# A change to a kernel

A Trainium2 kernel in raw Bass. Each change is traced through the code before it is run; then its result is given, and at the end why.

## The inputs

From the reference program:

~~~python
kernel_name = 'mk_adaln_ffn_d1_seqx_r8_3f3190'
~~~

The reference program's inputs, by name, type and shape:

~~~text
x: float32 [8, 256, 128]
cond_8: float32 [8, 8]
L0_cond_skill_gate: float32 [8, 128, 512]
L0_cond_skill_up: float32 [8, 128, 512]
L0_cond_skill_down: float32 [8, 512, 128]
L0_cond_shared_gate: float32 [128, 512]
L0_cond_shared_up: float32 [128, 512]
L0_cond_shared_down: float32 [512, 128]
L0_ffn_shared_w1: float32 [256, 128]
L0_ffn_shared_w2: float32 [128, 256]
L0_ffn_expert_w1: float32 [8, 256, 128]
L0_ffn_expert_w2: float32 [8, 128, 256]
L0_ffn_router_w: float32 [8, 128]
L0_ffn_ln_gamma: float32 [128]
L0_ffn_ln_beta: float32 [128]
~~~

## The kernel

This version passes the check below. Parts that the changes do not touch are left out, as marked.

~~~python
from contextlib import ExitStack
import concourse.bass as bass
from concourse import mybir
P = 128
ALU = mybir.AluOpType
ACT = mybir.ActivationFunctionType
F32 = mybir.dt.float32
F16 = mybir.dt.float16
U32 = mybir.dt.uint32
AX = mybir.AxisListType.X
WS = 256.0
LN_EPS = 1e-5
MIN_SCALE = 1e-5
def span(start, size):
    return slice(start, start + size) if isinstance(start, int) else bass.ds(start, size)
def moe_adaln_ffn(nc, x, cond, g_w, u_w, d_w, sg_w, su_w, sd_w, fs1, fs2, fe1, fe2, router, gamma, beta, out):
    B, S, D = x.shape
    E, _, I = g_w.shape
    NE, F, _ = fe1.shape
    assert (B, S, D, E, I, NE, F) == (8, 256, P, 8, 512, 8, 256)
    T = B * S
    BT = 2 * S
    NB = T // BT
    NT = BT // P
    NJ = S // P
    W = 3 * I
    SH = E
    NF = NE + 1
    FC = F // P
    K2 = 2
    F2_DVE = 8
    DOWN_LAG = 3
    SHQ = 2 * B
    NQ = SHQ + 4 * B
    PARTS = [(0, NT), (NT, NT), (2 * NT, NT), (3 * NT, NJ), (3 * NT + NJ, NJ)]
    TT = NB * NT
    X_PIECES = [(0, NJ), (NJ, NJ), (NT, NT), (2 * NT, NT), (3 * NT, NT)]
    X_BY_STEP = {0: 1, 2: 2, 4: 3, 8: 4, 12: 5}
    X_BESIDE = {0: 1, 2: 2, 5: 3, 9: 4}
    SPLIT_PARTS = [[] for _ in range(3)] + [[(k // 3, k % 3) for k in (2 * s, 2 * s + 1)] for s in range(12)] + [[]]
    STATISTICS_AT = [(1, 3), (2, 2), (3, 2)]
    NORM_AT = [(1, 6), (2, 4), (3, 4)]
    FEATURES_AT = [(2, 0), (2, 5), (3, 6)]
    LOGITS_AT = [(2, 1), (2, 6), (3, 7)]
    NG = 2
    G0 = [0, 2 * NT]
    GN = [2 * NT, NT + NJ]
    GP = [2, 4]
    GT = [n + NE - 1 for n in GN]
    DN = TT - NJ
    RUNS = [[3, 3, 2], [3, 3]]
    PIECES = [(0, 0, 3), (0, 3, 6), (0, 6, 8), (1, 8, 10), (1, 10, 12), (1, 12, 13), (1, 13, 14)]
    TILE_UNITS = [(0, 0, 4), (0, 4, 4), (0, 8, 4), (0, 12, 3), (1, 0, 4), (1, 4, 3), (1, 7, 3), (1, 10, 3)]
    assert all(sum(n for g, _, n in TILE_UNITS if g == h) == GT[h] for h in range(NG))
    UNITS = ([("shared", n) for n in range(3)] + [("tiles", j) for j in range(4)] + [("shared", 3)]
             + [("tiles", j) for j in range(4, 8)] + [("dense", d) for d in range(NE // 2)])
    TU = [UNITS.index(("tiles", j)) for j in range(len(TILE_UNITS))]
    LAST_SHARED = UNITS.index(("shared", NB - 1))
    SPLITS = [u for u, (kind, _) in enumerate(UNITS) if kind != "dense"]
    RING = [u for u in SPLITS if u != LAST_SHARED]
    sorted_dram = [nc.dram_tensor(f"sorted_scratch{g}", (GT[g] * P, D), F32, kind="Internal").ap() for g in range(NG)]
    routed_dram = [nc.dram_tensor(f"routed_scratch{g}", (GT[g] * P, D), F32, kind="Internal").ap() for g in range(NG)]
    with ExitStack() as ctx:
        def sb(name, shape, dt=F32):
            return ctx.enter_context(nc.sbuf_tensor(name, shape, dt))
        def sem(name):
            return ctx.enter_context(nc.semaphore(name))
        def group_units(g):
            return [j for j, (h, _, _) in enumerate(TILE_UNITS) if h == g]
# ... lines 70 to 72 left out
        earlier = sb("earlier", [P, P], F16)
# ... lines 74 to 91 left out
        SH_SLOT = 4
        SLOTS = [3, 1, 0, 2, SH_SLOT, 3, 1, 0]
# ... lines 94 to 97 left out
        at = NF * F + NF * F // 2
# ... lines 99 to 129 left out
        shared = sb("shared", [P, T])
# ... lines 131 to 138 left out
        h_all = sb("h_all", [P, T])
# ... lines 140 to 165 left out
        hsT = [sb(f"hsT{r}", [P, BT]) for r in range(2)]
        routed = sb("routed", [P, TT, D])
        def bank(name):
            return ctx.enter_context(nc.psum_tensor(name, [P, 512], F32))
# ... lines 170 to 176 left out
        ps_y = [ps_gate[1], ps_up[1]]
        ps_hT = ps_out
# ... lines 179 to 239 left out
        w2_done = sem("w2_done")
        hs_in = [sem(f"hs_in{j}") for j in range(len(TILE_UNITS))]
        ht_done = sem("ht_done")
        ht_taken = sem("ht_taken")
        hx_hi = sem("hx_hi")
        hx_done = sem("hx_done")
        z_done = sem("z_done")
        silu_done = sem("silu_done")
        y_done = sem("y_done")
        y_taken = sem("y_taken")
        dense_step = sem("dense_step")
        gates_done = sem("gates_done")
        y_stored = [sem(f"y_stored{g}") for g in range(NG)]
        gate_tanh = sem("gate_tanh")
        gstep = sem("gstep")
        prob_done = sem("prob_done")
        out_ready = sem("out_ready")
        out_stored = sem("out_stored")
        block = ctx.enter_context(nc.Block())
        def w_cols(e, part, col):
            return span(e * (2 * W) + (part * W + col), P)
        def raw_cols(slot, part):
            return region[:, span(slot * W + part * I, I)]
        def raw_down(slot):
            return raw_cols(slot, 2).rearrange("p (c d) -> p c d", d=D)
        def w_hi(e, col, size):
            return span(e * (2 * W) + col, size)
        def w_lo(e, col, size):
            return span(e * (2 * W) + (W + col), size)
        def spread(ap, n):
            return ap.unsqueeze(2).broadcast_to([P, ap.shape[1], n])
        def over_rows(ap, n):
            return ap.unsqueeze(1).broadcast_to([P, n, ap.shape[1]])
        def part_cols(part):
            first, tiles = PARTS[part]
            return [(first + t, slice((first + t) % NT * P, ((first + t) % NT + 1) * P)) for t in range(tiles)]
        def c_tile(t):
            return c_sb[:, t % (2 * NT) * P:(t % (2 * NT) + 1) * P]
        def unit_rows(j):
            _, first, tiles = TILE_UNITS[j]
            return slice(first * P, (first + tiles) * P)
        def hx_of(u):
            return hx_last if u == LAST_SHARED or UNITS[u][0] == "dense" else hx16[RING.index(u) % 2]
        def split_no(u):
            return SPLITS.index(u if UNITS[u][0] != "dense" else LAST_SHARED)
        @block.sync
        def _(sp):
            def load_x(n):
                first, tiles = X_PIECES[n]
                b, nb = first // NJ, tiles // NJ
                sp.dma_start(x_tok[:, first * P:(first + tiles) * P].rearrange("p (b r) -> p b r", b=nb),
                             x[b:b + nb].rearrange("b (p j) d -> p b (j d)", j=NJ)).then_inc(x_in[n], 16)
            def load_expert(e):
                slot, done = SLOTS[e], expert_in[e % 2]
                if e >= 2:
                    sp.wait_ge(done, 48 * (e // 2))
                users = [at for at in range(e) if SLOTS[at] == slot]
                if users:
                    sp.wait_ge(wlo_done, users[-1] + 1)
                if slot == SH_SLOT:
                    sp.wait_ge(shared_split, 2)
                sp.dma_start(raw_cols(slot, 0), g_w[e]).then_inc(done, 16)
                sp.dma_start(raw_cols(slot, 1), u_w[e]).then_inc(done, 16)
                sp.dma_start(raw_down(slot), d_w[e].rearrange("(c p) d -> p c d", p=P)).then_inc(done, 16)
# ... lines 304 to 336 left out
            def load_sorted(j):
                g, _, n = TILE_UNITS[j]
                for r, n_run in enumerate(RUNS[g]):
                    sp.wait_ge(scattered[g][r], 16 * n_run)
                sp.dma_start(hs_sb[j][:, 0:n, :],
                             sorted_dram[g][unit_rows(j)].rearrange("(i p) d -> p i d", p=P)).then_inc(hs_in[j], 16)
            def store_routed(j):
                g, _, n = TILE_UNITS[j]
                sp.wait_ge(y_taken, TU[j] + 1)
                sp.dma_start(routed_dram[g][unit_rows(j)].rearrange("(i p) d -> p i d", p=P),
                             y_sb[j][:, 0:n, :]).then_inc(y_stored[g], 16)
# ... lines 348 to 350 left out
            for j in group_units(1):
                load_sorted(j)
            for j in range(len(TILE_UNITS)):
                store_routed(j)
            def store(first, n, ready, count):
                sp.wait_ge(ready, count)
                sp.dma_start(out[first:first + n].rearrange("b (p j) d -> p b (j d)", j=NJ),
                             x_tok[:, first * S:(first + n) * S].rearrange("p (b r) -> p b r", b=n)
                             ).then_inc(out_stored, 16)
            store(0, 3, out_ready, 2)
            store(3, 1, out_ready, 3)
            store(4, 1, out_ready, 4)
            store(B - 1, 1, y_taken, len(UNITS))
            store(5, 1, out_ready, 5)
            store(6, 1, out_ready, 7)
            sp.wait_ge(out_stored, 16 * 6)
        @block.tensor
        def _(pe):
            def gate_up(Q, e):
                half, batch = Q % 2, Q // 2 if Q < SHQ else (Q - SHQ) // 4
                xs = slice(batch * S, (batch + 1) * S)
                for bank_, base, used, done in ((ps_gate[half], 0, gelu_done, gate_done),
                                                (ps_up[half], I, prod_done, gu_done)):
                    if Q >= 2:
# ... lines 375 to 377 left out
                    for m in range(2):
                        col = base + (2 * half + m) * P
                        dst = bank_[:, m * S:(m + 1) * S]
                        pe.matmul(dst, w16[:, w_cols(e, 0, col)], x16[:, 0, xs], start=True, stop=False)
                        pe.matmul(dst, w16[:, w_cols(e, 0, col)], x16[:, 1, xs], start=False, stop=False)
                        last = pe.matmul(dst, w16[:, w_cols(e, 1, col)], x16[:, 0, xs], start=False, stop=True)
                    last.then_inc(done, 1)
            def down_shared(Q):
# ... lines 386 to 397 left out
                last.then_inc(down_done, 1)
            def down(Q, e):
                batch, first, final = (Q - SHQ) // 4, Q % 4 == 0, Q % 4 == 3
                if first:
                    if batch < 2:
                        pe.wait_ge(shared_taken, B + batch - 1)
                    else:
                        pe.wait_ge(out_taken, batch - 1)
                pe.wait_ge(alo_done, Q - SHQ + 1)
                for t in range(NJ):
                    dst = ps_out[batch % 2][:, t * P:(t + 1) * P]
                    for m in range(2):
                        col = 2 * I + (2 * (Q % 2) + m) * P
                        hi, lo = (a16[:, Q % 4, part, m * S + t * P:m * S + (t + 1) * P] for part in range(2))
                        pe.matmul(dst, hi, w16[:, w_cols(e, 0, col)], start=first and t == m == 0, stop=False)
                        pe.matmul(dst, hi, w16[:, w_cols(e, 1, col)], start=False, stop=False)
                        last = pe.matmul(dst, lo, w16[:, w_cols(e, 0, col)], start=False, stop=final and t == m == 1)
                last.then_inc(down_done, 1)
            def x_transpose(n):
                pe.wait_ge(x_in[n], 16)
                if n >= 2:
                    pe.wait_ge(xlo_done, n - 1)
                first, tiles = X_PIECES[n]
                for t in range(tiles):
                    last = pe.transpose(x_bank[n][:, t * P:(t + 1) * P],
                                        x_tok[:, (first + t) * P:(first + t + 1) * P], ident[:, :])
                last.then_inc(xt_done, 1)
            def to_features(part, bank_free, count):
                pe.wait_ge(norm_done, part + 1)
                pe.wait_ge(bank_free, count)
                for t, cols in part_cols(part):
                    last = pe.transpose(ps_b[:, cols], norm[:, t, :], ident[:, :])
                last.then_inc(t2_done, 1)
            def logits(part):
                at = PARTS[part][0] % NT * P
                pe.wait_ge(h_done, part + 1)
                for i, (t, _) in enumerate(part_cols(part)):
                    last = pe.matmul(ps_b[:, at + i * NE:at + (i + 1) * NE], h_all[:, t * P:(t + 1) * P],
                                     routerT[:, :], start=True, stop=True)
                last.then_inc(logits_done, 1)
            def second_weights(k, bank_, bank_free, count):
                pe.wait_ge(bank_free, count)
                for f in range(2 * k, min(2 * k + 2, NF)):
                    if f < F2_DVE:
                        pe.wait_ge(wq_dve, f + 1)
                    else:
                        pe.wait_ge(wq_pool, f - F2_DVE + 1)
                    for c in range(FC):
                        last = pe.transpose(bank_[:, (f % 2) * F + c * P:(f % 2) * F + (c + 1) * P],
                                            f2_raw[:, f * F + c * P:f * F + (c + 1) * P], ident[:, :])
                last.then_inc(w2t_done, 1)
            def ranks(g):
                pe.wait_ge(chosen_done, GP[g])
                wide = (GN[g] + 1) * NE
                picks = chosen_e[g][:, :, :].rearrange("p t e -> p (t e)")
                pe.matmul(ps_b[:, 0:wide], earlier[:, :], picks, start=True, stop=False)
                for s in range(1, GN[g] + 1):
                    last = pe.matmul(ps_b[:, s * NE:wide], ones[:, :], picks[:, 0:wide - s * NE], start=False,
                                     stop=s == GN[g])
                last.then_inc(rank_done, 1)
            def chosen(m):
                at = (m // 2) * 8 + m % 2
                return pe.value_load(top_i[0:1, at:at + 1], min_val=0, max_val=E - 1)
            def warm_up(n):
                for _ in range(n):
                    pe.matmul(ps_out[1][:, 0:2 * P], zeros16[:, 0:P], zeros16[:, :], start=True, stop=True)
# ... lines 464 to 482 left out
            for Q in range(SHQ, NQ):
# ... lines 484 to 506 left out
                else:
                    down(Q - DOWN_LAG, experts[Q - DOWN_LAG])
            def sorted_T(j):
                n = TILE_UNITS[j][2]
                pe.wait_ge(hs_in[j], 16)
                if j >= 2:
                    pe.wait_ge(ht_taken, j - 1)
                else:
                    pe.wait_ge(out_taken, B - 1 + j)
                for t in range(n):
                    last = pe.transpose(ps_hT[j % 2][:, t * P:(t + 1) * P], hs_sb[j][:, t, :], ident[:, :])
                last.then_inc(ht_done, 1)
            tile_experts = {}
            def experts_of(g):
                pe.wait_ge(tiles_ready, g + 1)
                _, tile_experts[g] = nc.values_load_multi_w_load_instructions(
                    tile_e[g][0:1, :], engines=[mybir.EngineType.PE], min_val=1, max_val=NE, bass_reorder=False,
                    skip_runtime_bounds_check_because="tile_tables takes the minimum of a count and NE - 1, and adds 1")
            def tile_expert(j, t):
                g, first, _ = TILE_UNITS[j]
                return tile_experts[g][first + t]
            def first_layer(u):
                kind, at = UNITS[u]
                hx = hx_of(u)
                pe.wait_ge(hx_done, split_no(u) + 1)
                if kind == "shared":
                    pe.wait_ge(tern_in[0], 16 * FC)
                else:
                    pe.wait_ge(tern_in[1], 16 * FC * NE)
                for k in range(2):
                    if u == 0:
                        pe.wait_ge((gelu_done, prod_done)[k], NQ - 1)
                    else:
                        pe.wait_ge(silu_done, 2 * u + k - 1)
                    if kind == "shared":
                        for part in range(2):
                            last = pe.matmul(ps_z[k][:, :], tern1T[:, k * P:(k + 1) * P], hx[:, part, :],
                                             start=part == 0, stop=part == 1)
                    elif kind == "dense":
                        f = 2 * at + k + 1
                        for c in range(FC):
                            for part in range(2):
                                last = pe.matmul(ps_z[k][:, c * S:(c + 1) * S],
                                                 tern1T[:, f * F + c * P:f * F + (c + 1) * P], hx[:, part, S:2 * S],
                                                 start=part == 0, stop=part == 1)
                    else:
                        for t in range(2 * k, min(2 * k + 2, TILE_UNITS[at][2])):
                            for c in range(FC):
                                w = tern1T[:, bass.ds(tile_expert(at, t) * F + c * P, P)]
                                col = (t % 2) * F + c * P
                                for part in range(2):
                                    last = pe.matmul(ps_z[k][:, col:col + P], w, hx[:, part, t * P:(t + 1) * P],
                                                     start=part == 0, stop=part == 1)
                    last.then_inc(z_done, 1)
            def second_layer(u):
                kind, at = UNITS[u]
                pe.wait_ge(w2_done, 1 if kind == "shared" else 5)
                if u < 2:
                    pe.wait_ge((gelu_done, prod_done)[u], NQ)
                else:
                    pe.wait_ge(y_taken, u - 1)
                pe.wait_ge(silu_done, 2 * u + 2)
                for t in range(TILE_UNITS[at][2] if kind == "tiles" else NT):
                    for c in range(FC):
                        if kind == "shared":
                            s = s_sb[(2 * u + c) % 4][:, t * P:(t + 1) * P]
                            w = w2q[:, c * P:(c + 1) * P]
                        elif kind == "dense":
                            s = s_sb[(2 * u + t // NJ) % 4][:, c * S + t % NJ * P:c * S + (t % NJ + 1) * P]
                            f = 2 * at + t // NJ + 1
                            w = w2q[:, f * F + c * P:f * F + (c + 1) * P]
                        else:
                            col = (t % 2) * F + c * P
                            s = s_sb[(2 * u + t // 2) % 4][:, col:col + P]
                            w = w2q[:, bass.ds(tile_expert(at, t) * F + c * P, P)]
                        last = pe.matmul(ps_y[u % 2][:, t * P:(t + 1) * P], s, w, start=c == 0, stop=c == FC - 1)
                last.then_inc(y_done, 1)
            first_layer(0)
            down(NQ - 3, experts[NQ - 3])
            down(NQ - 2, experts[NQ - 2])
            first_layer(1)
            down(NQ - 1, experts[NQ - 1])
            to_features(3, ldif_done, 3)
            sorted_T(0)
            second_layer(0)
            logits(3)
            first_layer(2)
            sorted_T(1)
            ranks(1)
            second_layer(1)
            experts_of(0)
            for u in range(TU[0], len(UNITS)):
                if u == LAST_SHARED:
                    sorted_T(4)
                if u == TU[7] + 1:
                    second_layer(u - 1)
                first_layer(u)
                if u == LAST_SHARED:
                    experts_of(1)
                    sorted_T(5)
                elif u + 2 in TU[2:4] + TU[6:]:
                    sorted_T(TU.index(u + 2))
                if u == TU[1]:
                    to_features(4, slots_ready, 2)
                if u == TU[2]:
                    logits(4)
                if u != TU[7] + 1:
# ... lines 614 to 616 left out
        def _(act):
# ... lines 618 to 623 left out
            def shared_hi(part):
                act.wait_ge(shared_in[part], 16)
                act.activation(w16[:, w_hi(SH, part * I, I)], raw_cols(SH_SLOT, part), ACT.Copy,
                               scale=WS).then_inc(whi_done, 1)
            def x_hi(n):
                act.wait_ge(xt_done, n + 1)
                first, tiles = X_PIECES[n]
                act.activation(x16[:, 0, first * P:(first + tiles) * P], x_bank[n][:, 0:tiles * P],
                               ACT.Copy).then_inc(xhi_done, 1)
            def expert_hi(e, part):
                act.wait_ge(expert_in[e % 2], 48 * (e // 2 + 1))
                act.activation(w16[:, w_hi(e, part * I, I)], raw_cols(SLOTS[e], part), ACT.Copy,
                               scale=WS).then_inc(whi_done, 1)
            def gelu(Q):
                act.wait_ge(gate_done, Q + 1)
                if Q >= 2:
                    act.wait_ge(prod_done, Q - 1)
                act.activation(g_sb[:, Q % 2, :], ps_gate[Q % 2][:, :], ACT.Gelu_apprx_tanh,
                               scale=1.0 / WS).then_inc(gelu_done, 1)
            def act_part_hi(Q):
                act.wait_ge(prod_done, Q + 1)
                act.wait_ge(down_done, Q - 3)
                act.activation(a16[:, Q % 4, 0, :], a_sb[:, Q % 2, :], ACT.Copy).then_inc(ahi_done, 1)
# ... lines 647 to 649 left out
            def take_shared(b):
                act.wait_ge(down_done, 2 * b + 2)
                act.activation(shared[:, b * S:(b + 1) * S], ps_out[b % 2][:, 0:S], ACT.Copy,
                               scale=1.0 / WS).then_inc(shared_taken, 1)
# ... lines 654 to 665 left out
            def abs_sums(f):
                if f >= 1:
                    act.wait_ge(abs_done, f)
                for c in range(FC):
                    act.activation(abs_junk[:, c * P:(c + 1) * P], f1_raw[:, (f * FC + c) * P:(f * FC + c + 1) * P],
                                   ACT.Abs, scale=1.0 / D, accum_out=sums[:, 3 * f + c:3 * f + c + 1])
                act.activation(abs_junk[:, F:2 * F], f2_raw[:, f * F:(f + 1) * F], ACT.Abs, scale=1.0 / F,
                               accum_out=sums[:, 3 * f + FC:3 * f + FC + 1]).then_inc(abs_done, 1)
            def second_weights(k, bank_):
                cols = slice(2 * k * F, min(2 * k + 2, NF) * F)
                act.wait_ge(w2t_done, k + 1)
                act.activation(w2q[:, cols], bank_[:, 0:cols.stop - cols.start], ACT.Copy).then_inc(w2_done, 1)
            def normalise(part):
                act.wait_ge(rstd_done, part + 1)
                for t, _ in part_cols(part):
                    last = act.activation(norm[:, t, :], c_tile(t), ACT.Identity,
                                          bias=shift[:, t % NT:t % NT + 1], scale=rstd[:, t % NT:t % NT + 1])
                last.then_inc(norm_done, 1)
            def features(part):
                first, tiles = PARTS[part]
                act.wait_ge(t2_done, part + 1)
                act.activation(h_all[:, first * P:(first + tiles) * P],
                               ps_b[:, first % NT * P:(first % NT + tiles) * P], ACT.Identity, bias=beta_sb[:, :],
                               scale=gamma_sb[:, :]).then_inc(h_done, 1)
# ... lines 690 to 694 left out
            for Q in range(SHQ, NQ):
# ... lines 696 to 719 left out
                if (i, q) in FEATURES_AT:
                    features(FEATURES_AT.index((i, q)))
            def sorted_features(j):
                n = TILE_UNITS[j][2] * P
                act.wait_ge(ht_done, j + 1)
                if j >= 2:
                    act.wait_ge(hx_done, split_no(TU[j - 2]) + 1)
                act.activation(hsT[j % 2][:, 0:n], ps_hT[j % 2][:, 0:n], ACT.Identity, bias=beta_sb[:, :],
                               scale=gamma_sb[:, :]).then_inc(ht_taken, 1)
            def silu(u):
                kind, at = UNITS[u]
                if u >= 2:
                    act.wait_ge(y_done, u - 1)
                if kind == "tiles":
                    g, first, n = TILE_UNITS[at]
                    act.wait_ge(tile_scales, g + 1)
                for k in range(2):
                    dst = s_sb[(2 * u + k) % 4]
                    act.wait_ge(z_done, 2 * u + k + 1)
                    if kind == "shared":
                        last = act.activation(dst[:, :], ps_z[k][:, :], ACT.Silu, scale=scales[:, k:k + 1])
                    elif kind == "dense":
                        for c in range(FC):
                            f = 2 * at + k + 1
                            last = act.activation(dst[:, c * S:(c + 1) * S], ps_z[k][:, c * S:(c + 1) * S], ACT.Silu,
                                                  scale=scales[:, 3 * f + c:3 * f + c + 1])
                    else:
                        for t in range(2 * k, min(2 * k + 2, n)):
                            for c in range(FC):
                                col = (t % 2) * F + c * P
                                last = act.activation(dst[:, col:col + P], ps_z[k][:, col:col + P], ACT.Silu,
                                                      scale=tile_scale[g][:, c, first + t:first + t + 1])
                    last.then_inc(silu_done, 1)
            act.activation(abs_junk[:, 0:NT], neg_half[:, :], ACT.Silu)
            act.wait_ge(thr_done, NF)
            silu(0)
            act_part_hi(NQ - 1)
            normalise(3)
            features(3)
            sorted_features(0)
            silu(1)
            normalise(4)
            silu(2)
            sorted_features(1)
            for u in range(TU[0], len(UNITS)):
                silu(u)
                if u == TU[1]:
                    features(4)
                if u == TU[5]:
                    act.wait_ge(ldif_done, len(PARTS))
                    act.activation(lth[:, :, :], ldif[:, :, :], ACT.Tanh, scale=0.5).then_inc(gate_tanh, 1)
                if u + 2 in TU[2:]:
                    sorted_features(TU.index(u + 2))
        @block.vector
        def _(dve):
            def weight_lo(e, slot, part):
                return dve.scalar_tensor_tensor(out=w16[:, w_lo(e, part * I, I)], in0=raw_cols(slot, part),
                                                scalar=WS, in1=w16[:, w_hi(e, part * I, I)],
                                                op0=ALU.mult, op1=ALU.subtract)
            def x_lo(n):
                dve.wait_ge(xhi_done, n + 1)
                first, tiles = X_PIECES[n]
                cols = slice(first * P, (first + tiles) * P)
                dve.tensor_tensor(x16[:, 1, cols], x_bank[n][:, 0:tiles * P], x16[:, 0, cols],
                                  ALU.subtract).then_inc(xlo_done, 1)
# ... lines 785 to 790 left out
            def choose_experts(b):
                dve.max(top_v[:, b, :], cond_sb[:, b, :]).then_inc(pick, 1)
                dve.wait_ge(pick, 2 * b + 1)
                dve.max_index(top_i[:, b * 8:(b + 1) * 8], top_v[:, b, :], cond_sb[:, b, :]).then_inc(pick, 1)
            def product(Q, weight):
                dst = a32[:, Q % 4, :] if Q < SHQ else a_sb[:, Q % 2, :]
                dve.wait_ge(gelu_done, Q + 1)
                dve.wait_ge(gu_done, Q + 1)
                if 4 <= Q < SHQ:
                    dve.wait_ge(down_done, Q - 3)
                if Q >= SHQ + 2:
                    dve.wait_ge(alo_done, Q - SHQ - 1)
                dve.scalar_tensor_tensor(out=dst, in0=g_sb[:, Q % 2, :], scalar=weight,
                                         in1=ps_up[Q % 2][:, :], op0=ALU.mult, op1=ALU.mult).then_inc(prod_done, 1)
            def act_part_lo(Q):
                dve.wait_ge(ahi_done, Q - SHQ + 1)
                dve.wait_ge(down_done, Q - 3)
                dve.tensor_tensor(a16[:, Q % 4, 1, :], a_sb[:, Q % 2, :], a16[:, Q % 4, 0, :],
                                  ALU.subtract).then_inc(alo_done, 1)
# ... lines 810 to 832 left out
            def take_batch(b):
                n = b // 2
                dve.wait_ge(down_done, SHQ + 4 * b + 4)
                if n >= 2:
                    dve.wait_ge(norm_done, n - 1)
                dve.scalar_tensor_tensor(out=c_sb[:, b % 4 * S:(b % 4 + 1) * S], in0=ps_out[b % 2][:, 0:S],
                                         scalar=1.0 / (WS * WS), in1=shared[:, b * S:(b + 1) * S],
                                         op0=ALU.mult, op1=ALU.add).then_inc(out_taken, 1)
            def statistics(part):
                first, tiles = PARTS[part]
                cols = slice(first % NT, first % NT + tiles)
                dve.wait_ge(out_taken, (first + tiles) // NJ)
                for t, _ in part_cols(part):
                    last = dve.bn_stats(stats[:, t % NT, :], c_tile(t))
                last.then_inc(stats_done, 1)
                dve.wait_ge(stats_done, 2 * part + 1)
                for t, _ in part_cols(part):
                    last = dve.bn_aggr(mean_var[:, t % NT, :], stats[:, t % NT, :])
                last.then_inc(stats_done, 1)
                dve.wait_ge(stats_done, 2 * part + 2)
                if part >= 1:
                    dve.wait_ge(rstd_done, min(part, 3))
                dve.tensor_scalar(var_e[:, cols], mean_var[:, cols, 1], LN_EPS, None, ALU.add)
                dve.tensor_scalar(neg_mean[:, cols], mean_var[:, cols, 0], -1.0, None, ALU.mult).then_inc(var_done, 1)
            def choose(part):
                first, n = PARTS[part]
                at = first % NT * P
                lg = ps_b[:, at:at + n * NE].rearrange("p (t e) -> p t e", e=NE)
                mine = ldif[:, first:first + n, :]
                if first >= DN:
                    picks = dense_e[:, :, :]
                else:
                    g = int(first >= G0[1])
                    picks = chosen_e[g][:, first - G0[g]:first - G0[g] + n, :]
                dve.wait_ge(logits_done, part + 1)
                dve.tensor_reduce(lmax[:, 0:n], lg, AX, ALU.max).then_inc(lmax_done, 1)
                dve.wait_ge(lmax_done, part + 1)
                dve.tensor_tensor(mine, lg, spread(lmax[:, 0:n], NE), ALU.subtract).then_inc(ldif_done, 1)
                dve.wait_ge(ldif_done, part + 1)
                dve.scalar_tensor_tensor(out=score[:, 0:n, :], in0=mine, scalar=0.0, in1=rank_desc[:, 0:n, :],
                                         op0=ALU.is_ge, op1=ALU.mult).then_inc(score_done, 1)
                dve.wait_ge(score_done, part + 1)
                dve.tensor_reduce(smax[:, 0:n], score[:, 0:n, :], AX, ALU.max).then_inc(smax_done, 1)
                dve.wait_ge(smax_done, part + 1)
                dve.tensor_tensor(picks, score[:, 0:n, :], spread(smax[:, 0:n], NE),
                                  ALU.is_equal).then_inc(chosen_done, 1)
            SS = 10
            def sort(g):
                n = GN[g]
                picks = chosen_e[g][:, 0:n, :]
                rank = ps_b[:, 0:n * NE].rearrange("p (t e) -> p t e", e=NE)
                count = ps_b[:, n * NE:(n + 1) * NE]
                dve.wait_ge(sort_const, 1)
                dve.wait_ge(rank_done, g + 1)
                dve.tensor_tensor(over[:, :, 0:n], spread(count, n), tile_start[:, :, 0:n],
                                  ALU.is_gt).then_inc(sstep, 1)
                dve.wait_ge(sstep, SS * g + 1)
                dve.tensor_reduce(n_tiles[:, :], over[:, :, 0:n], AX, ALU.add).then_inc(sstep, 1)
                dve.wait_ge(sstep, SS * g + 2)
                dve.tensor_tensor(n_below[:, :, :], over_rows(n_tiles[:, :], NE), below_e[:, :, :],
                                  ALU.mult).then_inc(sstep, 1)
                dve.wait_ge(sstep, SS * g + 3)
                dve.tensor_reduce(first_tile[:, :], n_below[:, :, :], AX, ALU.add).then_inc(sstep, 1)
                dve.wait_ge(sstep, SS * g + 4)
                dve.tensor_tensor(end_tile[:, :], first_tile[:, :], n_tiles[:, :], ALU.add)
                dve.scalar_tensor_tensor(out=place[:, 0:n, :], in0=over_rows(first_tile[:, :], n), scalar=float(P),
                                         in1=rank, op0=ALU.mult, op1=ALU.add).then_inc(sstep, 1)
                dve.wait_ge(sstep, SS * g + 5)
                dve.tensor_tensor(place[:, 0:n, :], place[:, 0:n, :], picks, ALU.mult).then_inc(sstep, 1)
                dve.wait_ge(sstep, SS * g + 6)
                dve.tensor_reduce(slot_f[:, 0:n], place[:, 0:n, :], AX, ALU.add).then_inc(sstep, 1)
                dve.wait_ge(sstep, SS * g + 7)
                dve.tensor_scalar(slot_u[g][:, :], slot_f[:, 0:n], 0.0, None, ALU.add).then_inc(slots_ready, 1)
            def tile_tables(g):
                tiles = GT[g]
# ... lines 908 to 917 left out
                dve.wait_ge(thr_done, NF)
                for c in range(FC):
                    last = dve.tensor_tensor(tile_sc[:, c, 0:tiles, :], tile_is[:, 0:tiles, :],
                                             over_rows(of_expert[:, :, c], tiles), ALU.mult)
                last.then_inc(sstep, 1)
                dve.wait_ge(sstep, SS * g + 10)
                for c in range(FC):
                    last = dve.tensor_reduce(tile_scale[g][:, c, :], tile_sc[:, c, 0:tiles, :], AX, ALU.add)
                last.then_inc(tile_scales, 1)
            def split(u):
                kind, at = UNITS[u]
                dst, no = hx_of(u), split_no(u)
                if kind == "shared":
                    n, src = BT, h_all[:, at * BT:(at + 1) * BT]
                    dve.wait_ge(h_done, len(PARTS) if u == LAST_SHARED else at + 1)
                else:
                    n = TILE_UNITS[at][2] * P
                    src = hsT[at % 2][:, 0:n]
                    dve.wait_ge(ht_taken, at + 1)
                if u in RING and RING.index(u) >= 2:
                    dve.wait_ge(z_done, 2 * RING[RING.index(u) - 2] + 2)
                dve.tensor_copy(dst[:, 0, 0:n], src).then_inc(hx_hi, 1)
                dve.wait_ge(hx_hi, no + 1)
                dve.tensor_tensor(dst[:, 1, 0:n], src, dst[:, 0, 0:n], ALU.subtract).then_inc(hx_done, 1)
            def add_shared(u):
                n = UNITS[u][1]
                mine = x_tok[:, n * BT:(n + 1) * BT]
                dve.wait_ge(y_done, u + 1)
                dve.tensor_tensor(mine, ps_y[u % 2][:, :], mine, ALU.add).then_inc(y_taken, 1)
            def take_routed(u):
                j = UNITS[u][1]
                n = TILE_UNITS[j][2]
                dve.wait_ge(y_done, u + 1)
                dve.tensor_copy(y_sb[j][:, 0:n, :].rearrange("p i d -> p (i d)"),
                                ps_y[u % 2][:, 0:n * P]).then_inc(y_taken, 1)
            def add_dense(u):
                d = UNITS[u][1]
                dve.wait_ge(gates_done, 1)
                dve.wait_ge(y_done, u + 1)
                dve.wait_ge(y_taken, u)
                for k in range(2):
                    for t in range(NJ):
                        mine = x_tok[:, (DN + t) * P:(DN + t + 1) * P]
                        y = ps_y[u % 2][:, (k * NJ + t) * P:(k * NJ + t + 1) * P]
                        last = dve.scalar_tensor_tensor(out=mine, in0=y, scalar=gate[:, t, 2 * d + k:2 * d + k + 1],
                                                        in1=mine, op0=ALU.mult, op1=ALU.add)
                    if k == 0:
                        last.then_inc(dense_step, 1)
                        dve.wait_ge(dense_step, d + 1)
                last.then_inc(y_taken, 1)
            def round_second(f):
                two = slice(3 * f + FC, 3 * f + 3)
                f2 = f2_raw[:, f * F:(f + 1) * F]
                dve.wait_ge(thr_done, f + 1)
                for sign, (dst, op) in enumerate(((above2, ALU.is_gt), (below2, ALU.is_lt))):
                    last = dve.tensor_scalar(dst[:, :], f2, halves[:, sign, two], scales[:, two], op, ALU.mult)
                last.then_inc(second_dve, 1)
                dve.wait_ge(second_dve, f + 1)
                dve.tensor_tensor(f2, above2[:, :], below2[:, :], ALU.subtract).then_inc(wq_dve, 1)
                dve.wait_ge(wq_dve, f + 1)
            seconds = [(0, 3), (0, 5), (0, 7), (1, 1), (1, 4), (1, 7), (2, 3), (2, 5)]
            dve.wait_ge(pick, 2 * B + 2)
            for Q in range(SHQ, NQ):
# ... lines 981 to 987 left out
                if (i, q) == (3, 5):
                    split(1)
                if (i, q) in STATISTICS_AT:
                    statistics(STATISTICS_AT.index((i, q)))
                if (i, q) in LOGITS_AT[:2]:
                    choose(LOGITS_AT.index((i, q)))
                if (i, q) == (3, 4):
                    tile_tables(0)
                if (i, q) == (2, 4):
                    split(0)
                if (i, q) == (3, 0):
                    sort(0)
                if q == 6:
                    take_batch(2 * i)
                if (i, q) == (3, 6):
                    statistics(3)
                if (i, q) in seconds:
                    round_second(seconds.index((i, q)))
            def take(u):
                kind, _ = UNITS[u]
                if kind == "tiles":
                    take_routed(u)
                elif kind == "shared":
                    add_shared(u)
                else:
                    add_dense(u)
            act_part_lo(NQ - 1)
            choose(2)
            split(2)
            take_batch(B - 1)
            statistics(4)
            split(TU[0])
            choose(3)
            take(0)
            sort(1)
            split(TU[1])
            take(1)
            take(2)
            def routing():
                dve.wait_ge(gate_tanh, 1)
                dve.tensor_scalar(lden[:, :, :], lth[:, :, :], -1.0, 1.0, ALU.mult, ALU.add).then_inc(gstep, 1)
                dve.wait_ge(gstep, 1)
                dve.reciprocal(lden[:, :, :], lden[:, :, :]).then_inc(gstep, 1)
                dve.wait_ge(gstep, 2)
# ... lines 1032 to 1037 left out
                dve.wait_ge(prob_done, 1)
                dve.wait_ge(chosen_done, len(PARTS))
                dve.tensor_tensor(gate[:, :, :], dense_e[:, :, :], spread(prob[:, DN:TT], NE),
                                  ALU.mult).then_inc(gates_done, 1)
            def finish(k):
                _, first, last_tile = PIECES[k]
                dve.wait_ge(gathered[k], 16 * (last_tile - first))
                for t in range(first, last_tile):
                    mine = x_tok[:, t * P:(t + 1) * P]
                    last = dve.scalar_tensor_tensor(out=mine, in0=routed[:, t, :], scalar=prob[:, t:t + 1], in1=mine,
                                                    op0=ALU.mult, op1=ALU.add)
                last.then_inc(out_ready, 1)
            for u in range(TU[0], len(UNITS)):
                kind, at = UNITS[u]
                if u + 2 in SPLITS:
                    split(u + 2)
                if u == TU[1]:
                    tile_tables(1)
                if u == TU[4]:
                    choose(4)
                if u == TU[6]:
                    routing()
                take(u)
                if kind == "dense" and at == 0:
                    finish(0)
                    finish(1)
                elif kind == "dense" and at < 3:
                    finish(at + 1)
            for k in range(4, len(PIECES)):
                finish(k)
        @block.gpsimd
        def _(pool):
            pool.memset(zeros[:, :], 0.0).then_inc(zeros_done, 1)
            pool.memset(ident[:, :], 0.0).then_inc(const_step, 1)
            pool.wait_ge(const_step, 1)
            pool.affine_select(out=ident[:, :], in_=ident[:, :], compare_op=ALU.not_equal, fill=1.0, base=0,
                               pattern=[[-1, P]], channel_multiplier=1).then_inc(const_step, 1)
            pool.wait_ge(const_step, 2)
# ... lines 1076 to 1097 left out
            def round_first(f):
                all3 = slice(3 * f, 3 * f + 3)
                pool.wait_ge(abs_done, f + 1)
                pool.tensor_scalar(scales[:, all3], sums[:, all3], MIN_SCALE, None, ALU.max).then_inc(tstep, 1)
                pool.wait_ge(tstep, 2 * f + 1)
                for sign in range(2):
# ... lines 1104 to 1116 left out
            def round_second(f):
                two = slice(3 * f + FC, 3 * f + 3)
                f2 = f2_raw[:, f * F:(f + 1) * F]
                for sign, (dst, op) in enumerate(((above2p, ALU.is_gt), (below2p, ALU.is_lt))):
                    last = pool.tensor_scalar(dst[:, :], f2, halves[:, sign, two], scales[:, two], op, ALU.mult)
                last.then_inc(second_pool, 1)
                pool.wait_ge(second_pool, f - F2_DVE + 1)
                pool.tensor_tensor(f2, above2p[:, :], below2p[:, :], ALU.subtract).then_inc(wq_pool, 1)
                pool.wait_ge(wq_pool, f - F2_DVE + 1)
            def deviation(part):
                first, tiles = PARTS[part]
                cols = slice(first % NT, first % NT + tiles)
                pool.wait_ge(var_done, part + 1)
                if part >= 1:
                    pool.wait_ge(norm_done, min(part, 3))
                pool.tensor_tensor(rstd[:, cols], var_e[:, cols], neg_half[:, cols], ALU.pow).then_inc(pow_done, 1)
                pool.wait_ge(pow_done, part + 1)
                pool.tensor_tensor(shift[:, cols], neg_mean[:, cols], rstd[:, cols], ALU.mult).then_inc(rstd_done, 1)
            def scatter(g, r):
                for t in range(sum(RUNS[g][:r]), sum(RUNS[g][:r + 1])):
                    pool.indirect_dma_start(out=sorted_dram[g],
                                            out_offset=bass.IndirectOffsetOnAxis(ap=slot_u[g][:, t:t + 1], axis=0),
                                            in_=norm[:, G0[g] + t, :], in_offset=None).then_inc(scattered[g][r], 16)
            def gather(k):
                g, first, last_tile = PIECES[k]
                pool.wait_ge(y_stored[g], 16 * len(group_units(g)))
                for t in range(first, last_tile):
                    at = t - G0[g]
                    pool.indirect_dma_start(out=routed[:, t, :], out_offset=None, in_=routed_dram[g],
                                            in_offset=bass.IndirectOffsetOnAxis(ap=slot_u[g][:, at:at + 1], axis=0)
                                            ).then_inc(gathered[k], 16)
# ... lines 1148 to 1170 left out
_INS = ["x", "cond_8", "L0_cond_skill_gate", "L0_cond_skill_up", "L0_cond_skill_down", "L0_cond_shared_gate",
        "L0_cond_shared_up", "L0_cond_shared_down", "L0_ffn_shared_w1", "L0_ffn_shared_w2", "L0_ffn_expert_w1",
        "L0_ffn_expert_w2", "L0_ffn_router_w", "L0_ffn_ln_gamma", "L0_ffn_ln_beta"]
def kernel(**inputs):
# ... lines 1175 to 1179 left out
    for name in _INS:
        a = np.ascontiguousarray(inputs[name])
        arrays[f"in_{name}"] = a
        args.append(nc.dram_tensor(f"in_{name}", a.shape, mybir.dt.from_np(a.dtype), kind="ExternalInput").ap())
    out = nc.dram_tensor("out", arrays["in_x"].shape, F32, kind="ExternalOutput").ap()
# ... lines 1185 to 1188 left out
~~~

## The check

Each version is built for the chip and then run in the instruction-level simulator with its race detector on. The run must end, and the outputs must be finite and agree with the reference within bounds. A version can fail by a data race, a semaphore race, a deadlock, NaN or inf, wrong values, a read of memory that it has not written, or a refusal by the build. The simulator fills memory that was never written with NaN and refuses most reads of bytes that still belong to an earlier tile.

## Change 1, to the kernel above

~~~diff
--- before.py
+++ after.py
@@ -246,6 +246,7 @@
         z_done = sem("z_done")
         silu_done = sem("silu_done")
         y_done = sem("y_done")
+        y_half = sem("y_half")
         y_taken = sem("y_taken")
         dense_step = sem("dense_step")
         gates_done = sem("gates_done")
@@ -360,8 +361,8 @@
             store(0, 3, out_ready, 2)
             store(3, 1, out_ready, 3)
             store(4, 1, out_ready, 4)
+            store(5, 1, out_ready, 5)
             store(B - 1, 1, y_taken, len(UNITS))
-            store(5, 1, out_ready, 5)
             store(6, 1, out_ready, 7)
             sp.wait_ge(out_stored, 16 * 6)
         @block.tensor
@@ -558,15 +559,16 @@
                                     last = pe.matmul(ps_z[k][:, col:col + P], w, hx[:, part, t * P:(t + 1) * P],
                                                      start=part == 0, stop=part == 1)
                     last.then_inc(z_done, 1)
-            def second_layer(u):
+            def second_layer(u, tiles=None):
                 kind, at = UNITS[u]
+                n = TILE_UNITS[at][2] if kind == "tiles" else NT
                 pe.wait_ge(w2_done, 1 if kind == "shared" else 5)
                 if u < 2:
                     pe.wait_ge((gelu_done, prod_done)[u], NQ)
                 else:
                     pe.wait_ge(y_taken, u - 1)
                 pe.wait_ge(silu_done, 2 * u + 2)
-                for t in range(TILE_UNITS[at][2] if kind == "tiles" else NT):
+                for t in tiles or range(n):
                     for c in range(FC):
                         if kind == "shared":
                             s = s_sb[(2 * u + c) % 4][:, t * P:(t + 1) * P]
@@ -580,19 +582,22 @@
                             s = s_sb[(2 * u + t // 2) % 4][:, col:col + P]
                             w = w2q[:, bass.ds(tile_expert(at, t) * F + c * P, P)]
                         last = pe.matmul(ps_y[u % 2][:, t * P:(t + 1) * P], s, w, start=c == 0, stop=c == FC - 1)
-                last.then_inc(y_done, 1)
+                    if kind == "dense" and t == NJ - 1:
+                        last.then_inc(y_half, 1)
+                    if t == n - 1:
+                        last.then_inc(y_done, 1)
             first_layer(0)
-            down(NQ - 3, experts[NQ - 3])
-            down(NQ - 2, experts[NQ - 2])
+            for Q in range(NQ - 3, NQ):
+                down(Q, experts[Q])
+            sorted_T(0)
             first_layer(1)
-            down(NQ - 1, experts[NQ - 1])
+            second_layer(0, range(NJ))
             to_features(3, ldif_done, 3)
-            sorted_T(0)
-            second_layer(0)
+            second_layer(0, range(NJ, NT))
             logits(3)
-            first_layer(2)
             sorted_T(1)
             ranks(1)
+            first_layer(2)
             second_layer(1)
             experts_of(0)
             for u in range(TU[0], len(UNITS)):
@@ -750,13 +755,13 @@
                                 last = act.activation(dst[:, col:col + P], ps_z[k][:, col:col + P], ACT.Silu,
                                                       scale=tile_scale[g][:, c, first + t:first + t + 1])
                     last.then_inc(silu_done, 1)
+            act_part_hi(NQ - 1)
             act.activation(abs_junk[:, 0:NT], neg_half[:, :], ACT.Silu)
             act.wait_ge(thr_done, NF)
             silu(0)
-            act_part_hi(NQ - 1)
+            sorted_features(0)
             normalise(3)
             features(3)
-            sorted_features(0)
             silu(1)
             normalise(4)
             silu(2)
@@ -924,21 +929,30 @@
                 for c in range(FC):
                     last = dve.tensor_reduce(tile_scale[g][:, c, :], tile_sc[:, c, 0:tiles, :], AX, ALU.add)
                 last.then_inc(tile_scales, 1)
-            def split(u):
+            def split_source(u):
                 kind, at = UNITS[u]
-                dst, no = hx_of(u), split_no(u)
                 if kind == "shared":
-                    n, src = BT, h_all[:, at * BT:(at + 1) * BT]
+                    return BT, h_all[:, at * BT:(at + 1) * BT]
+                n = TILE_UNITS[at][2] * P
+                return n, hsT[at % 2][:, 0:n]
+            def split_high(u):
+                kind, at = UNITS[u]
+                n, src = split_source(u)
+                if kind == "shared":
                     dve.wait_ge(h_done, len(PARTS) if u == LAST_SHARED else at + 1)
                 else:
-                    n = TILE_UNITS[at][2] * P
-                    src = hsT[at % 2][:, 0:n]
                     dve.wait_ge(ht_taken, at + 1)
                 if u in RING and RING.index(u) >= 2:
                     dve.wait_ge(z_done, 2 * RING[RING.index(u) - 2] + 2)
-                dve.tensor_copy(dst[:, 0, 0:n], src).then_inc(hx_hi, 1)
-                dve.wait_ge(hx_hi, no + 1)
+                dve.tensor_copy(hx_of(u)[:, 0, 0:n], src).then_inc(hx_hi, 1)
+            def split_low(u):
+                n, src = split_source(u)
+                dst = hx_of(u)
+                dve.wait_ge(hx_hi, split_no(u) + 1)
                 dve.tensor_tensor(dst[:, 1, 0:n], src, dst[:, 0, 0:n], ALU.subtract).then_inc(hx_done, 1)
+            def split(u):
+                split_high(u)
+                split_low(u)
             def add_shared(u):
                 n = UNITS[u][1]
                 mine = x_tok[:, n * BT:(n + 1) * BT]
@@ -953,9 +967,12 @@
             def add_dense(u):
                 d = UNITS[u][1]
                 dve.wait_ge(gates_done, 1)
-                dve.wait_ge(y_done, u + 1)
                 dve.wait_ge(y_taken, u)
                 for k in range(2):
+                    if k == 0:
+                        dve.wait_ge(y_half, d + 1)
+                    else:
+                        dve.wait_ge(y_done, u + 1)
                     for t in range(NJ):
                         mine = x_tok[:, (DN + t) * P:(DN + t + 1) * P]
                         y = ps_y[u % 2][:, (k * NJ + t) * P:(k * NJ + t + 1) * P]
@@ -999,8 +1016,6 @@
                     sort(0)
                 if q == 6:
                     take_batch(2 * i)
-                if (i, q) == (3, 6):
-                    statistics(3)
                 if (i, q) in seconds:
                     round_second(seconds.index((i, q)))
             def take(u):
@@ -1012,14 +1027,16 @@
                 else:
                     add_dense(u)
             act_part_lo(NQ - 1)
+            statistics(3)
             choose(2)
             split(2)
             take_batch(B - 1)
             statistics(4)
-            split(TU[0])
             choose(3)
+            split_high(TU[0])
+            sort(1)
+            split_low(TU[0])
             take(0)
-            sort(1)
             split(TU[1])
             take(1)
             take(2)
@@ -1061,9 +1078,12 @@
                 if kind == "dense" and at == 0:
                     finish(0)
                     finish(1)
-                elif kind == "dense" and at < 3:
-                    finish(at + 1)
-            for k in range(4, len(PIECES)):
+                if kind == "dense" and at == 1:
+                    finish(2)
+                    finish(3)
+                if kind == "dense" and at == 2:
+                    finish(4)
+            for k in range(5, len(PIECES)):
                 finish(k)
         @block.gpsimd
         def _(pool):
~~~

### Trace

1. The diff, in order.
 - New semaphore `y_half`.
 - SP: `store(5, 1, out_ready, 5)` moves ahead of the store that waits on `y_taken`.
 - `second_layer(u, tiles=None)` takes a subset of tiles. `y_done` rises at `t == n - 1`, and dense units also raise `y_half` at `t == NJ - 1`. Banks: `ps_y`.
 - PE tail reordered: `down` 45 to 47, `sorted_T(0)`, `first_layer(1)`, half of `second_layer(0)`, `to_features(3)`, the other half, `logits(3)`, `sorted_T(1)`, `ranks(1)`, `first_layer(2)`. Banks: `ps_out`, `ps_b`, `ps_y`, `ps_z`.
 - ACT: `act_part_hi(47)` and `sorted_features(0)` earlier.
 - DVE: `split` cut into high and low; `add_dense` waits on `y_half`; `statistics(3)` leaves the loop; `sort(1)` moves between the halves of a split; `finish` calls shift.

2. Constants: NQ = 48, NT = 4, NJ = 2, TT = 16. Units 0 to 2 are shared, 3 to 6 tiles, 7 shared, 8 to 11 tiles, 12 to 15 dense. `TU` = [3,4,5,6,8,9,10,11], and `RING` omits 7.

3. SP stores. `out_ready` reaches 5 after pieces 0 to 4, which end at tile 12. Store 5 covers batch 5, tiles 10 and 11, so the count covers it. `store(B - 1, ...)` still waits `y_taken` 16, and store 6 waits 7. There are still six stores for `16 * 6`. Could store 5 block a store that something needs? Nothing but the last wait consumes `out_stored`, and `finish(4)` does not wait on a store. Closed.

4. Subsets in `second_layer`. For u = 0 the first call does t = 0, 1 and raises nothing, because `kind` is shared; the second does t = 2, 3 and raises `y_done` to 1. `tiles or range(n)` sees nonempty ranges. Each t opens and closes its own group (`start=c == 0`, `stop=c == FC - 1`), and intervening work goes to `ps_b`. A later start clears bits of the bank but not the data of finished groups, as the PSUM page of the Trainium skill states. For tile units with n = 3, t = 2 is the last, so `y_done` rises once per unit. Closed.

5. PE tail against ACT and DVE: is there a cycle?
 - `first_layer(0)` needs `gelu_done` and `prod_done` 47 and `hx_done` 1 (`split(0)` at (2,4)). `down(47)` needs `alo_done` 32, from `act_part_lo(47)`, which needs `ahi_done` 32. `act_part_hi(47)` now stands before the `thr_done` wait and needs `prod_done` 48 and `down_done` 44, both produced without the tail.
 - `sorted_T(0)` needs `out_taken` 7: `take_batch(6)` at (3,6). It writes `ps_out[0]`; batch 7 uses `ps_out[1]`. Its load needs the group 0 scatters, which follow `sort(0)` at (3,0). The Pool calls are in lines left out, so their interleaving is not seen; even a wait on `var_done` 5 ahead of them would need only `take_batch(7)`, which follows `down(47)`, already ahead on PE.
 - `first_layer(1)` needs `hx_done` 2 and `silu_done` 2, from `silu(0)`, which precedes `sorted_features(0)`.
 - `to_features(3)` needs `norm_done` 4, then `ldif_done` 3. `normalise(3)` follows `sorted_features(0)`; `rstd_done` 4 needs `var_done` 4 from `statistics(3)`, issued before `choose(2)`.
 - `logits(3)` needs `h_done` 4. `sorted_T(1)` needs `out_taken` 8. `ranks(1)` needs `chosen_done` 4, from `choose(3)`, which now precedes `split_high(3)`.
 - `first_layer(2)` needs `hx_done` 3 and `silu_done` 3 and 4, from `silu(1)`, fed by `first_layer(1)`. `silu(2)` then gets `z_done` 6 and `y_done` 1.
 No back edge appears.

6. DVE tail. `statistics(3)` waits `out_taken` 7 and `rstd_done` 3, so reuse of `var_e` columns 0 and 1 waits for Pool. `split_high(3)` waits `ht_taken` 1 and `z_done` 4 (`RING[1]` = 1), which frees `hx16[1]`. `sort(1)` waits `rank_done` 2 and touches no `hx16`. `split_low(3)` waits `hx_hi` 4, and the hx_hi order 0, 1, 2, 3 is kept. `split(4)` waits `ht_taken` 2, from `sorted_features(1)` after `silu(2)`; that chain needs `ranks(1)` but not `take(0)`. `take(2)` needs `second_layer(2)`, whose `y_taken` 1 comes from `take(0)`. Closed.

7. `ps_b` in the tail: `to_features(3)` after `ldif_done` 3, `features(3)` before `logits(3)` by `h_done` 4, `choose(3)` before `ranks(1)` by `chosen_done` 4, and `sort(1)` before `to_features(4, slots_ready, 2)`. Whole-bank ordering holds there.

8. `finish`. Pieces 0 and 1 follow d0, pieces 2 and 3 follow d1, piece 4 follows d2, then 5 and 6: each once. Piece 3 needs `gathered[3]`, which needs the group 1 stores at `y_taken` up to 12; `take(11)` precedes. No cycle.

9. `add_dense` with `y_half`. For u = 12, d = 0, PE runs t = 0, 1 into `ps_gate[1][:, 0:256]`, then `last.then_inc(y_half, 1)`, and goes straight on with t = 2, 3 into columns 256 to 511. DVE at k = 0 does `dve.wait_ge(y_half, d + 1)` and reads `ps_y[u % 2]` columns 0 to 255 as `in0`. Are the bytes ready? Yes: PE writes land in issue order, and the count per unit is exact (d + 1).

10. But what holds DVE's k = 0 read apart from PE's t = 2, 3 writes? The bank is `bank(name)`, [P, 512] F32, which is 2 KiB per partition: exactly one PSUM bank. Both accesses span all 128 partitions, so all four quadrants. Between `y_half` and `y_done` PE executes four more matmuls with no wait on DVE. The removed `dve.wait_ge(y_done, u + 1)` ahead of the loop was the line that kept PE out of the bank; now it stands only at k = 1.

11. Does disjointness of columns help? The Trainium skill's PSUM page says no: a TensorE write and a VectorE read in one bank and quadrant collide even at disjoint columns, without arbitration, and colliding reads mostly return wrong data.

12. Could another wait order them? `dve.wait_ge(y_taken, u)` concerns the preceding unit, which DVE itself finished. `gates_done` is set by DVE's own `routing()` at unit 10. Neither follows t = 3. If DVE is late, PE may already be done, yet nothing enforces that. The same pattern repeats at units 13, 14 and 15, in alternating banks. At k = 1 `y_done` is met, so that half is clean. The next write of that bank waits `y_taken`, so no further clash.

13. Weighing. Stores, splits, tail order and finishes close, with no cycle found. The standing fault is the `y_half` read of `ps_y[u % 2]` beside PE's later writes of the same bank in the dense units. Its byte ranges are disjoint, so it counts only as a bank conflict, which the check lists among data races. The forecast is a data race at the first dense unit; the remaining doubt is whether the detector judges the bank by order or only by actual overlap in time.

Verdict before the run: it fails with a data race (chance of passing: 24 in 100).

### Result

The version failed with a data race.

~~~text
PsumBankConflict: PSUM bank conflict (core 0): DVE READ(ps_gate1) and the earlier PE WRITE(ps_gate1) both use PSUM bank 1, partitions 0-31, and nothing orders them: the earlier instruction is PE instruction #1393 and engine DVE is only synchronized with PE instructions through #1389.
Prior Instruction I-5083 :  PE Matmult out=[dt.float32@ps_gate1_set+384:[[512, 128], [1, 128]]] in=[dt.float32@region_set+640:[[7680, 128], [1, 128]], dt.float32@region_set+5376:[[7680, 128], [1, 128]]] start_tensor_calc=False stop_tensor_calc=True tile_size=(128, 128) tile_position=(0, 0)  update:S[y_done]++1
Current Instruction I-6412 : DVE TensorScalarPtr wait:S[y_half]>=1 out=[dt.float32@x_tok_set+1792:[[2048, 128], [1, 128]]] in=[dt.float32@ps_gate1_set:[[512, 128], [1, 128]], dt.float32@gate_set:[[16, 128], [1, 1]], dt.float32@x_tok_set+1792:[[2048, 128], [1, 128]]] op0=AluOpType.mult reverse0=False op1=AluOpType.add reverse1=False apply_transpose=False is_tensor_scalar_addr=False is_scalar_tensor_tensor=True is_tensor_tensor_scan=False negate_second_output=False 
~~~

## Trying a fix

Step 10 found it: DVE's `y_half` wait synchronizes through PE #1389, while #1393 writes `ps_gate1` at offset 384, four matmuls later. Ordered columns do not order the bank. A separate bank, idle `ps_hT`, for dense tiles 2 and 3 keeps the early half.

~~~diff
--- before.py
+++ after.py
@@ -282,4 +282,6 @@
         def hx_of(u):
             return hx_last if u == LAST_SHARED or UNITS[u][0] == "dense" else hx16[RING.index(u) % 2]
+        def y_bank(u, t):
+            return ps_hT[u % 2] if UNITS[u][0] == "dense" and t >= NJ else ps_y[u % 2]
         def split_no(u):
             return SPLITS.index(u if UNITS[u][0] != "dense" else LAST_SHARED)
@@ -569,4 +571,6 @@
                     pe.wait_ge(y_taken, u - 1)
                 pe.wait_ge(silu_done, 2 * u + 2)
+                if kind == "dense":
+                    pe.wait_ge(ht_taken, len(TILE_UNITS))
                 for t in tiles or range(n):
                     for c in range(FC):
@@ -582,5 +586,5 @@
                             s = s_sb[(2 * u + t // 2) % 4][:, col:col + P]
                             w = w2q[:, bass.ds(tile_expert(at, t) * F + c * P, P)]
-                        last = pe.matmul(ps_y[u % 2][:, t * P:(t + 1) * P], s, w, start=c == 0, stop=c == FC - 1)
+                        last = pe.matmul(y_bank(u, t)[:, t * P:(t + 1) * P], s, w, start=c == 0, stop=c == FC - 1)
                     if kind == "dense" and t == NJ - 1:
                         last.then_inc(y_half, 1)
@@ -976,5 +980,5 @@
                     for t in range(NJ):
                         mine = x_tok[:, (DN + t) * P:(DN + t + 1) * P]
-                        y = ps_y[u % 2][:, (k * NJ + t) * P:(k * NJ + t + 1) * P]
+                        y = y_bank(u, k * NJ + t)[:, (k * NJ + t) * P:(k * NJ + t + 1) * P]
                         last = dve.scalar_tensor_tensor(out=mine, in0=y, scalar=gate[:, t, 2 * d + k:2 * d + k + 1],
                                                         in1=mine, op0=ALU.mult, op1=ALU.add)
~~~

At all four dense units `y_half` now covers every write to the first bank and `y_done` those to the second. The new risk is reuse of `ps_hT`: `ht_taken` 8 follows its last ACT read, and `y_taken` u - 1 frees both banks of unit u - 2. No bank is added and no wait closes a cycle. A fault that the first message hid in the reordered `finish` calls remains possible, but none shows in the printed code. Chance of passing: 88 in 100.

The patched version passed the check.

The run confirms that the accesses no longer conflict once the dense halves use separate banks; the patched version was not run on a chip. The patch cures the fault and gives up no part of the change, but both `ps_hT` banks stay in use through the dense units. The added `ht_taken` wait was not tested alone and repeats an order already reached through `split(11)` and `first_layer(11)`. Putting `dve.wait_ge(y_done, u + 1)` back ahead of both halves would order the accesses, but it would give up the early start on `y_half`.

## Why change 1 failed

The deciding rule is on the Trainium skill's PSUM page: accesses of two engines must be kept apart by bank and quadrant, not by address. Before the change, `dve.wait_ge(y_done, u + 1)` ahead of both halves put every PE write of the unit before DVE's first read.

A chip would be harmed too if the accesses overlap in time: the PSUM page reports the collision error at disjoint columns as well, and colliding reads mostly returned wrong data.

The trace in hindsight. Steps 9 to 11 decided it, and they hold. One clause of step 13 is not supported: the check as printed does not name bank conflicts among the data races, though the result does class this one so. The result settles step 13's doubt: the detector objects to missing order, "nothing orders them". Step 5 leaned on left-out Pool calls and said so; the verdict did not need them.

To carry over. When a completion signal is split so that a consumer on another engine starts on half of a PSUM tile, check whether the producer still writes the other half in the same bank and quadrants; disjoint columns give no protection, so the halves need separate banks, separate quadrants or a wait that keeps the two engines' accesses apart, such as the full wait.
